# Two-layer cross-attention with routed and shared expert feed-forward blocks

A Trainium2 kernel in raw Bass, and a series of changes to it. Each change is traced through the code, then its result is given.

Five engine programs run in parallel: attention layer L0, its 32-expert feed-forward block, layer L1 and an 8-expert block, with `all_done` drains before layer L1 and before the 8-expert block. Attention is a software pipeline over 16 batches, in which SP spreads bf16 parts of queries and keys over rows of `QS`, PE forms scores, DVE and ACT take maxima and exponentials, and Pool does much of the splitting and the gathers. `X` holds the residual stream in SBUF, while `QSall` is the same memory as `QS` and is reused by both feed-forward blocks. Weights are loaded by DMAs that count on `w_f0`, `w_s0`, `w_f1` and similar semaphores. All ordering is explicit: every DMA adds 16, and readers wait for a full total.

## The inputs

The reference program's inputs, by name, type and shape:

~~~text
x: float32 [16, 128, 256]
ctx_2048: float32 [16, 128, 256]
g_xattn: float32 [2]
g_ffn: float32 [2]
L0_xattn_Wq: float32 [128, 128]
L0_xattn_bq: float32 [128]
L0_xattn_Wk: float32 [128, 128]
L0_xattn_bk: float32 [128]
L0_xattn_Wv: float32 [128, 128]
L0_xattn_bv: float32 [128]
L0_xattn_Wo: float32 [128, 128]
L0_xattn_bo: float32 [128]
L0_ffn_gate_w: float32 [32, 256]
L0_ffn_bias_corr: float32 [32]
L0_ffn_up_w: float32 [32, 128, 256]
L0_ffn_down_w: float32 [32, 256, 128]
L0_ffn_shared_up_w: float32 [512, 256]
L0_ffn_shared_down_w: float32 [256, 512]
L1_xattn_gamma: float32 []
L1_ffn_gate_w: float32 [8, 256]
L1_ffn_expert_gate: float32 [8, 176, 256]
L1_ffn_expert_up: float32 [8, 176, 256]
L1_ffn_expert_down: float32 [8, 256, 176]
L1_ffn_shared_gate: float32 [352, 256]
L1_ffn_shared_up: float32 [352, 256]
L1_ffn_shared_down: float32 [256, 352]
~~~

## The kernel

This version passes the check below. Parts that the changes do not touch are left out, as marked.

~~~python
from contextlib import ExitStack
import numpy as np
import concourse.bass as bass
from concourse import mybir
F32 = mybir.dt.float32
BF16 = mybir.dt.bfloat16
U32 = mybir.dt.uint32
I32 = mybir.dt.int32
ALU = mybir.AluOpType
ACT = mybir.ActivationFunctionType
AX = mybir.AxisListType
P = 128
NB, C, T = 16, 128, 256
E0, H0, CAP, K0 = 32, 128, 128, 4
HS = 512
E1, I1, ISH = 8, 176, 352
EPS = 1e-5
U = 4
GB = 4
NGRP = NB // GB
N_ENGINES = 5
K1 = 2
NT = NB * C * K1 // P + E1 - 1
ROW = T + 2
FAR = 65536.0
HALF = I1 // 2
GATHERS = 8
ZEROS = NT // 3
EARLY, PLACES = 18, 27
TOP = 1e30
TERMS = ((0, 0), (1, 0), (2, 0), (0, 1), (1, 1), (0, 2))
class Waits:
    def __init__(self, engine):
        self.engine = engine
        self.passed = {}
    def wait_ge(self, sem, value):
        if value > self.passed.get(sem.name, 0):
            self.engine.wait_ge(sem, value)
            self.passed[sem.name] = value
class Layer:
    def __init__(self, name, H, R, sem, before=None):
        self.name, self.first, self.H, self.R = name, name == "L0", H, R
        self.NQ, self.NP = H // 4, H // 2
# ... lines 44 to 68 left out
    def steps(self):
        return range(-4 if self.first else -6, NB + 2)
    def where(self, k):
        u = k % self.tiles
        return self.K * u, k // self.tiles
    def ahead(self, t, k):
        n = self.H * t + k + self.lead
        head = n % self.H
        return n // self.H, head ^ 1 if self.tiles == 2 else head, n
    def row_of_max(self, k):
        return 8 * (k % self.tiles) + k // self.tiles
def within(b):
    return 0 <= b < NB
def part_of(m, k):
    return m[:, k, :, :]
def attention_sp(e, w, A, M, loads):
    H, NQ = A.H, A.NQ
    for t in A.steps():
        b0, b1, b2, b4, b5 = t + 4, t + 3, t + 1, t - 1, t - 2
        if within(b0):
            w.wait_ge(A.vt, b0 - U + 1)
            if A.first:
                w.wait_ge(A.kp, b0 - U + 1)
            else:
                w.wait_ge(A.kc, b0 - U + 1)
            e.dma_start(M["Cb"][b0 % U][:, :], M["ctx_d"][:, b0, :]).then_inc(A.ldc[b0 % U], 16)
        def reciprocals():
            w.wait_ge(A.rr, b5 + 1)
            w.wait_ge(A.rb, b5 - 1)
            e.dma_start(M["rT"][b5 % 2][0:H, :], M["rdn"][:, 0:2 * H]).then_inc(A.rT, 16)
        if within(b1):
            QS, parts = M["QS"][b1 % U], M["QKs"][b1 % 2][:, :, :, :].rearrange("p k s t -> p (k s) t")
            w.wait_ge(A.res2, b1 + 1)
            w.wait_ge(A.st, A.NP * (b1 - U + 1))
            for k, (i, j) in enumerate(TERMS):
                x, y = 2 * i, 2 * j + 1
                pair = parts[:, x:y + 1:y - x, :] if y > x else parts[:, x:y - 1 if y else None:y - x, :]
                e.dma_start(QS[k:121 + k:8, :, :, :], pair).then_inc(A.sp[b1 % 2], 16)
                if k == 2 and within(b5):
                    reciprocals()
        elif within(b5):
            reciprocals()
        if within(b4):
            w.wait_ge(A.oe, (NQ // 2) * (b4 + 1))
            w.wait_ge(A.rr, b4)
            e.dma_start(M["dn"][:, 0:2 * H], M["OS"][1:98:32, 0:NQ, :]).then_inc(A.den, 16)
            w.wait_ge(A.pm, b4 - 1)
            e.dma_start(M["on"][b4 % 2][:, :], M["OS"][0:P:NQ, 0:NQ, :]).then_inc(A.num, 16)
        if within(b2):
            w.wait_ge(A.mt, b2 + 1)
            w.wait_ge(A.st, A.NP * (b2 - U + 1))
            e.dma_start(M["QS"][b2 % U][A.K - 1:P:A.K, :, 0, :], M["mxT"][b2 % 2][0:H, :]).then_inc(A.mrow[b2 % 2], 16)
            if b2 > 0:
                loads(e, w, b2 - 1)
        elif t >= NB - 1:
            loads(e, w, t)
def attention_pool(e, w, A, M):
    H = A.H
    for t in A.steps():
        b0, b5, b7 = t + 4, t - 2, t + 6
        Q, S = M["QKc"][b0 % 2], M["QKs"][b0 % 2]
        if within(b0):
            w.wait_ge(A.ve, b0 + 1)
            w.wait_ge(A.xn, b0 - 1)
            e.tensor_tensor(M["rs"][b0 % 2][:, :], M["ve"][b0 % 2][:, :], M["mhalf"][:, :], ALU.pow).then_inc(A.rs, 1)
            if A.first:
                w.wait_ge(A.rs, b0 + 1)
                w.wait_ge(A.kp, b0)
                e.tensor_scalar(M["Xn"][:, :], M["X"][:, b0, :], M["mv"][b0 % 2][:, 0:1], M["rs"][b0 % 2][:, 0:1],
                                ALU.subtract, ALU.mult).then_inc(A.xn, 1)
                w.wait_ge(A.sp[b0 % 2], 96 * ((A.n0 + b0) // 2))
                w.wait_ge(A.kc, b0 + 1)
                e.tensor_copy(part_of(S, 0), Q[:, :, :]).then_inc(A.cut0, 1)
        gathers = range(K0) if not A.first and within(b7) else range(0)
        def gather(k):
            w.wait_ge(A.ca, K0 * (b7 - 2) + k + 1)
            e.indirect_dma_start(
                out=M["GA"][K0 * (b7 % 2) + k], out_offset=None, in_=M["ye_d"],
                in_offset=bass.IndirectOffsetOnAxis(ap=M["GI"][:, b7, k:k + 1], axis=0),
                bounds_check=E0 * CAP - 1, oob_is_err=False).then_inc(A.ga[b7 % 2], 16)
        for k in gathers[0:2]:
            gather(k)
        if within(b0):
            w.wait_ge(A.cut0, b0 + 1)
            e.tensor_tensor(Q[:, :, :], Q[:, :, :], part_of(S, 0), ALU.subtract).then_inc(A.res1, 1)
            if A.first:
                w.wait_ge(A.res1, b0 + 1)
                e.tensor_copy(part_of(S, 1), Q[:, :, :]).then_inc(A.cut1, 1)
        for k in gathers[2:4]:
            gather(k)
        if within(b0):
            w.wait_ge(A.cut1, b0 + 1)
            w.wait_ge(A.res1, b0 + 1)
            e.tensor_tensor(part_of(S, 2), Q[:, :, :], part_of(S, 1), ALU.subtract).then_inc(A.res2, 1)
        if A.first and within(b5):
            w.wait_ge(A.yb, b5 + 1)
            e.tensor_tensor(M["X"][:, b5, :], M["X"][:, b5, :], M["rd"][:, :], ALU.add).then_inc(A.x, 1)
def attention_act(e, w, A, M):
    H, NQ, NP, M1 = A.H, A.NQ, A.NP, M["M1"]
    def rows_out(b):
        w.wait_ge(A.mtT, b + 1)
        w.wait_ge(A.mrow[b % 2], 16 * ((A.n0 + b) // 2))
        e.activation(M["mxT"][b % 2][0:H, :], M1[0:H, 256:512], ACT.Copy).then_inc(A.mt, 1)
# ... lines 172 to 177 left out
    def exponentials(b, m):
        pair = NP * b + m
        w.wait_ge(A.st, pair + 1)
        w.wait_ge(A.pv, pair // 2 - 1)
        e.activation(M["PX"][pair % 4][:, :], M["ST"][pair % 2][:, :], ACT.Exp, scale=A.scale).then_inc(A.exp, 1)
    for t in A.steps():
        b0, b2, b3, b4, b5 = t + 4, t + 1, t, t - 1, t - 2
        Q, S = M["QKc"][b0 % 2], M["QKs"][b0 % 2]
# ... lines 186 to 230 left out
def attention_pe(e, w, A, M):
    H, NQ, NP = A.H, A.NQ, A.NP
    M1, QSs = M["M1"], M["QS"]
    free = [None, 0]
    def bank():
        if free[0] is not None:
            w.wait_ge(free[0], free[1])
    def freed_by(sem, value):
        free[:] = sem, value
    def scores(t, k):
        c, kc, n = A.ahead(t, k)
        def for_maximum(a):
            row, g = A.where(kc)
            QS = QSs[c % U][row:row + A.K - 2, g, :, :]
# ... lines 245 to 281 left out
    def keys_of(b):
        w.wait_ge(A.ldc[b % U], 16 * ((A.n0 + b) // U + 1))
# ... lines 284 to 344 left out
def attention_dve(e, w, A, M):
    H, NQ, M1 = A.H, A.NQ, M["M1"]
    def statistics(b):
        w.wait_ge(M["w_x"], 16)
        if b >= U:
            w.wait_ge(M["w_x2"], 16)
        if not A.first:
            w.wait_ge(A.ca, K0 * (b + 1))
        e.bn_stats(M["st6"][b % 2][:, :], M["X"][:, b, :]).then_inc(A.stat, 1)
        w.wait_ge(A.stat, 2 * b + 1)
        w.wait_ge(A.xn, b - 1)
        e.bn_aggr(M["mv"][b % 2][:, :], M["st6"][b % 2][:, :]).then_inc(A.stat, 1)
        w.wait_ge(A.stat, 2 * b + 2)
        w.wait_ge(A.rs, b - 1)
        e.tensor_scalar(M["ve"][b % 2][:, :], M["mv"][b % 2][:, 1:2], EPS, None, ALU.add).then_inc(A.ve, 1)
# ... lines 360 to 366 left out
    def gathered(b, k):
        xb = M["X"][:, b, :]
        w.wait_ge(A.ga[b % 2], 16 * K0 * (b // 2 + 1))
        w.wait_ge(A.ca, K0 * b + k)
        e.scalar_tensor_tensor(out=xb, in0=M["GA"][K0 * (b % 2) + k], scalar=M["wr"][:, b, k:k + 1], in1=xb,
                               op0=ALU.mult, op1=ALU.add).then_inc(A.ca, 1)
    def reciprocals(b):
        w.wait_ge(A.den, 16 * (A.n0 + b + 1))
        w.wait_ge(A.rT, 16 * (A.n0 + b))
        e.reciprocal(M["rdn"][:, 0:2 * H], M["dn"][:, 0:2 * H]).then_inc(A.rr, 1)
    def normalized(b):
        w.wait_ge(A.num, 16 * (A.n0 + b + 1))
        w.wait_ge(A.rb, b + 1)
        e.tensor_tensor(M["on"][b % 2][:, :], M1[:, 256:512], M["on"][b % 2][:, :], ALU.mult).then_inc(A.on, 1)
# ... lines 381 to 419 left out
class Routed:
    def __init__(self, sem):
        one = lambda what: sem(f"f0_{what}")
        self.bn, self.rs, self.xn, self.row, self.tp, self.xt, self.lg, self.sig = (
            one(w) for w in ("bn", "rs", "xn", "row", "tp", "xt", "lg", "sig"))
        self.dve, self.pos, self.tab = (one(w) for w in ("dve", "pos", "tab"))
        self.up, self.relu, self.sq, self.dn, self.xs, self.xa = (one(w) for w in ("up", "relu", "sq", "dn", "xs", "xa"))
        self.et, self.ex, self.eu, self.er, self.es, self.ed, self.ey = (
            one(w) for w in ("et", "ex", "eu", "er", "es", "ed", "ey"))
        self.sty = [one(f"sty{u}") for u in range(4)]
        self.ga = [one(f"ga{u}") for u in range(GATHERS)]
        self.late = one("late")
        self.again = [one(f"again{u}") for u in range(E0 - PLACES)]
        self.at = {}
def up_chunk(n):
    return n // 4, n % 4
def ffn0_sp(e, w, G, A, M, d):
    w.wait_ge(A.st, A.NP * NB)
    for x in range(EARLY, PLACES):
        e.dma_start(M["EW"][x], M["ew_d"][x, :, :]).then_inc(G.late, 16)
    rows = M["xn_d"].rearrange("(b p) t -> p b t", p=P)
    for g in range(NGRP):
        w.wait_ge(G.xn, GB * g + GB)
        e.dma_start(rows[:, GB * g:GB * g + GB, :], M["XN"][:, GB * g:GB * g + GB, :]).then_inc(G.row, 16)
    for x in range(E0):
        w.wait_ge(G.ey, x + 1)
        e.dma_start(M["ye_d"][CAP * x:CAP * x + CAP, :], M["YE"][x % 4]).then_inc(G.sty[x % 4], 16)
        if x + PLACES < E0:
            w.wait_ge(G.ed, x + 1)
            e.dma_start(M["EW"][x], M["ew_d"][x + PLACES, :, :]).then_inc(G.again[x], 16)
        if x < 2:
            for got in holes(e, M, d, x):
                got.then_inc(G.late, 16)
    w.wait_ge(G.ed, PLACES)
    for n in range(2, U):
        for got in holes(e, M, d, n):
            got.then_inc(G.late, 16)
    w.wait_ge(G.late, 16 * (PLACES - EARLY + 2 * U))
    for k in range(4):
        w.wait_ge(G.sty[k], 16 * E0 // 4)
def ffn0_pool(e, w, G, M):
    for g in range(NGRP):
        w.wait_ge(G.bn, 3 * g + 3)
        e.tensor_tensor(M["frs"][:, GB * g:GB * g + GB], M["fve"][:, GB * g:GB * g + GB], M["mhalf4"][:, :],
                        ALU.pow).then_inc(G.rs, 1)
    w.wait_ge(G.row, 16 * NGRP)
    w.wait_ge(G.dve, G.at["TI"])
    for x in range(E0):
        w.wait_ge(G.et, x - GATHERS + 1)
        e.indirect_dma_start(
            out=M["GX"][x % GATHERS], out_offset=None, in_=M["xn_d"],
            in_offset=bass.IndirectOffsetOnAxis(ap=M["TI"][:, x:x + 1], axis=0),
            bounds_check=NB * C - 1, oob_is_err=False).then_inc(G.ga[x % GATHERS], 16)
def ffn0_pe(e, w, G, A, M):
    BK, XT = M["BK"], M["XT0"]
# ... lines 475 to 515 left out
    def table(q):
# ... lines 517 to 520 left out
        got.then_inc(G.tab, 1)
    w.wait_ge(M["w_f0"], M["n_f0"])
    w.wait_ge(A.exp, A.NP * NB)
    transposed(0)
    for g in range(NGRP):
        if g + 1 < NGRP:
            transposed(g + 1)
        logits(g)
    w.wait_ge(M["w_s0"], M["n_s0"])
    w.wait_ge(A.oe, A.NQ // 2 * NB)
    w.wait_ge(A.yb, NB)
# ... lines 532 to 546 left out
    down(3, 0, 1, 2, 3)
    w.wait_ge(M["w_e"], 16 * EARLY)
    w.wait_ge(G.late, 16 * (PLACES - EARLY))
    for x in range(E0 + 2):
        if x < E0:
            w.wait_ge(G.ga[x % GATHERS], 16 * (x // GATHERS + 1))
            w.wait_ge(G.ex, x - 1)
            for a in range(2):
# ... lines 555 to 558 left out
        if 0 <= y < E0:
# ... lines 560 to 562 left out
            if y >= PLACES:
                w.wait_ge(G.again[y - PLACES], 16)
            for a in range(2):
                got = e.matmul(BK[3 + y % 2][:, 0:P], M["EW"][y % PLACES][:, 128 * a:128 * a + 128],
# ... lines 567 to 569 left out
        if 0 <= y < E0:
# ... lines 571 to 573 left out
            e.matmul(BK[5 + y % 2][:, 0:T], M["EH"][y % 2], M["EW"][y % PLACES][:, 256:512],
                     start=True, stop=True).then_inc(G.ed, 1)
def ffn0_act(e, w, G, M):
    BK = M["BK"]
# ... lines 578 to 605 left out
    for x in range(E0 + 1):
# ... lines 607 to 611 left out
        if 0 <= y < E0:
            w.wait_ge(G.eu, y + 1)
            w.wait_ge(G.ed, y - 1)
            e.activation(M["EH"][y % 2], BK[3 + y % 2][:, 0:P], ACT.Relu).then_inc(G.er, 1)
def route_dve(e, w, G, M):
# ... lines 617 to 619 left out
    def step(got):
        got.then_inc(G.dve, 1)
        done[0] += 1
        w.wait_ge(G.dve, done[0])
# ... lines 624 to 649 left out
    step(e.tensor_scalar(hi1, hi1, 4.0, None, ALU.is_lt))
    step(e.tensor_tensor(v4, v4, g3(hi1).unsqueeze(3).to_broadcast([P, NB, Gr, 4]), ALU.mult))
    step(e.tensor_scalar(sb, sb, 0.0, None, ALU.add))
    for b in range(NB):
# ... lines 654 to 661 left out
    A = Ah[:, E0:E0 + NB * E0]
# ... lines 663 to 673 left out
    w.wait_ge(G.pos, 1)
    step(e.scalar_tensor_tensor(out=flat(key), in0=M["BK"][0], scalar=float(CAP), in1=ae, op0=ALU.min, op1=ALU.add))
    for b in range(NB):
        got = e.max(M["K8"][:, b, :], key[:, b, :])
    step(got)
    ki, ci, ei = M["ki"], M["ci"], M["ei"]
    step(e.tensor_copy(ki, M["K8"][:, :, 0:K]))
    e.tensor_scalar(ci, ki, 255, None, ALU.bitwise_and)
    step(e.tensor_scalar(ei, ki, 8, None, ALU.logical_shift_right))
    numbers = M["iota"][:, 1:E0 + 1].unsqueeze(1).to_broadcast([P, N, E0])
    each = lambda m, n: m.rearrange("p b k -> p (b k)").unsqueeze(2).to_broadcast([P, N, n])
    R, RR, OH = M["R"], M["RR"], M["OC"]
    step(e.tensor_tensor(R, numbers, each(ei, E0), ALU.is_equal))
    e.tensor_scalar(RR[:, :, 0, :], R, M["pcol"][:, 0:1], None, ALU.mult)
    batch = M["iota"][:, 0:NB].unsqueeze(2).to_broadcast([P, NB, K * E0])
    of_batch = lambda m: m.rearrange("p (b k) e -> p b k e", k=K)
    for k in range(K):
        e.tensor_tensor(of_batch(RR[:, :, 1, :])[:, :, k, :], of_batch(R)[:, :, k, :], batch[:, :, 0:E0], ALU.mult)
    at = M["iota"][:, 0:CAP].unsqueeze(1).to_broadcast([P, 16, CAP])
    for q in range(4):
        step(e.tensor_tensor(OH[:, 16 * q:16 * q + 16, :], at, each(ci, CAP)[:, 16 * q:16 * q + 16, :], ALU.is_equal))
        G.at["OH", q] = done[0]
    yield
    tab = M["BK"][7]
    w.wait_ge(G.tab, 4)
    step(e.tensor_scalar(M["TIf"][:, :], tab[:, E0:2 * E0], float(C), None, ALU.mult))
    step(e.tensor_tensor(M["TI"][:, :], M["TIf"][:, :], tab[:, 0:E0], ALU.add))
    G.at["TI"] = done[0]
    wt, val = M["wt"], M["val"]
    step(e.tensor_scalar(M["cf"], ci, float(CAP - 1), None, ALU.min))
    step(e.tensor_scalar(val, ci, float(CAP), None, ALU.is_lt))
    step(e.tensor_scalar(wt, ei, float(CAP), -float(CAP), ALU.mult, ALU.add))
    step(e.tensor_tensor(M["GI"][:, :, :], wt, M["cf"], ALU.add))
    RW = M["RW"]
    step(e.tensor_tensor(RW, of_batch(R), wd.unsqueeze(2).to_broadcast([P, NB, K, E0]), ALU.mult))
    step(e.tensor_reduce(wt, RW, AX.X, ALU.add))
    step(e.tensor_tensor(wt, wt, M["ws"][:, :].unsqueeze(2).to_broadcast([P, NB, K]), ALU.mult))
    step(e.tensor_tensor(wt, wt, val, ALU.mult))
    step(e.tensor_scalar(M["wr"][:, :, :], wt, M["tg"][:, 1:2], 2.5, ALU.mult, ALU.mult))
def ffn0_dve(e, w, G, A, M):
    BK, mv = M["BK"], M["fmv"]
    def statistics(g):
        for b in range(GB * g, GB * g + GB):
            w.wait_ge(A.x, b + 1)
            got = e.bn_stats(M["f6"][:, b, :], M["X"][:, b, :])
        got.then_inc(G.bn, 1)
        w.wait_ge(G.bn, 3 * g + 1)
        for b in range(GB * g, GB * g + GB):
            got = e.bn_aggr(mv[:, b, :], M["f6"][:, b, :])
        got.then_inc(G.bn, 1)
        w.wait_ge(G.bn, 3 * g + 2)
        e.tensor_scalar(M["fve"][:, GB * g:GB * g + GB], mv[:, GB * g:GB * g + GB, 1], EPS, None, ALU.add).then_inc(G.bn, 1)
    def normed_rows(g):
        w.wait_ge(G.rs, g + 1)
        for b in range(GB * g, GB * g + GB):
            e.tensor_scalar(M["XN"][:, b, :], M["X"][:, b, :], mv[:, b, 0:1], M["frs"][:, b:b + 1],
                            ALU.subtract, ALU.mult).then_inc(G.xn, 1)
    w.wait_ge(M["w_z"], 16 * ZEROS)
    w.wait_ge(M["w_f0"], M["n_f0"])
    e.memset(M["Ah"][:, 0:E0], 0.0)
    e.memset(M["S2"][:, 0:2 * E0], 0.0)
    e.memset(M["scb"][:, :, E0:E0 + K0], TOP)
    e.memset(M["onesh"][:, :], 1.0)
    e.tensor_copy(M["beforeh"][:, :], M["before"][:, :])
    e.tensor_scalar(M["eb"][:, :], M["iota"][:, 1:E0 + 1], 2.0 * CAP, None, ALU.mult)
    statistics(0)
    statistics(1)
    for g in range(NGRP):
        normed_rows(g)
        if g + 2 < NGRP:
            statistics(g + 2)
    routing = route_dve(e, w, G, M)
    next(routing)
    for _ in routing:
        pass
    for g in range(NGRP):
        w.wait_ge(G.xs, GB * g + GB)
        x, y = (M[m][:, GB * g:GB * g + GB, :].rearrange("p b t -> p (b t)") for m in ("X", "XN"))
        e.tensor_tensor(x, x, y, ALU.add).then_inc(G.xa, 1)
    for x in range(E0 + 1):
        if x < E0:
            h = M["EH"][x % 2]
            w.wait_ge(G.er, x + 1)
            e.tensor_tensor(h, h, h, ALU.mult).then_inc(G.es, 1)
        y = x - 1
        if 0 <= y < E0:
            w.wait_ge(G.ed, y + 1)
            w.wait_ge(G.sty[y % 4], 16 * (y // 4))
            e.tensor_copy(M["YE"][y % 4], BK[5 + y % 2][:, 0:T]).then_inc(G.ey, 1)
class Sparse:
    def __init__(self, sem, X):
        one = lambda what: sem(f"f1_{what}")
        self.bn, self.rs, self.xn, self.tp, self.xt, self.lg = (one(w) for w in ("bn", "rs", "xn", "tp", "xt", "lg"))
        self.dve, self.sm, self.ex, self.pos, self.scat = (one(w) for w in ("dve", "sm", "ex", "pos", "scat"))
        self.gate, self.up, self.si, self.hu, self.fd, self.fx = (one(w) for w in ("gate", "up", "si", "hu", "fd", "fx"))
        self.ldx, self.sty, self.base = X.sty, [one(f"sty{u}") for u in range(4)], 16 * E0 // 4
        self.th, self.ht, self.ey, self.di, self.dj = (one(w) for w in ("th", "ht", "ey", "di", "dj"))
        self.ldy = self.ldx + [one(f"ldy{u}") for u in range(4)]
        self.ldy_from = [self.base + 16 * len(range(u, NT, 4)) for u in range(4)] + [0] * 4
        self.x, self.st = one("x"), one("st")
        self.at = {}
def flat(m):
    return m[:, :, :].rearrange("p b e -> p (b e)")
SHARED = ((0, 128), (128, 128), (256, 96))
N_SHARED = len(SHARED) * NGRP
def shared_banks(M, n):
    return M["BK"][3 + 2 * (n % 2)], M["BK"][4 + 2 * (n % 2)]
def hidden_slot(g, k):
    return len(SHARED) * (g % 2) + k
def ffn1_pe(e, w, G, M):
    BK, XN, XT = M["BK"], M["XN1"], M["XT1"]
# ... lines 785 to 800 left out
    def shared_hidden(g, k):
        lo, size = SHARED[k]
        n = len(SHARED) * g + k
        gate, up = shared_banks(M, n)
        w.wait_ge(G.xt, 2 * NGRP)
# ... lines 806 to 814 left out
    def shared_down(g):
        w.wait_ge(G.hu, len(SHARED) * (g + 1))
        for b in range(GB):
            n = GB * g + b
# ... lines 819 to 823 left out
    def counts():
# ... lines 825 to 828 left out
        e.matmul(BK[0][:, NB * E1:NB * E1 + E1], M["ones"][:, :], M["C1"][:, NB, :], start=True, stop=True).then_inc(G.pos, 1)
    w.wait_ge(M["w_f1"], M["n_f1"])
    transposed(0)
    for g in range(NGRP):
# ... lines 833 to 850 left out
    for i in range(NT + 3):
        if i < NT:
            w.wait_ge(G.ldx[i % 4], G.base + 16 * (i // 4 + 1))
            w.wait_ge(G.xt, 2 * NGRP + i - 1)
            for a in range(2):
# ... lines 856 to 883 left out
def ffn1_act(e, w, G, M):
    BK = M["BK"]
    for g in range(NGRP):
        w.wait_ge(G.tp, g + 1)
        for a in range(2):
            e.activation(M["XT1"][:, a, 512 * g:512 * g + 512], BK[3 * (g % 2) + a][:, :], ACT.Copy).then_inc(G.xt, 1)
    w.wait_ge(G.sm, 1)
    e.activation(flat(M["pr"]), flat(M["lc"]), ACT.Exp).then_inc(G.ex, 1)
    for g in range(NGRP):
        for k, (lo, size) in enumerate(SHARED):
            n = len(SHARED) * g + k
            w.wait_ge(G.gate, n + 1)
            w.wait_ge(G.fd, GB * (g - 1))
            e.activation(M["HS"][0:size, hidden_slot(g, k), :], shared_banks(M, n)[0][0:size, :], ACT.Silu).then_inc(G.si, 1)
    for i in range(NT + 3):
        if i < NT:
            w.wait_ge(G.tp, NGRP + i + 1)
            w.wait_ge(G.up, N_SHARED + i - 1)
            e.activation(M["XeT1"][i % 2][:, :], BK[2 * (i % 2)][:, 0:T], ACT.Copy).then_inc(G.xt, 1)
        j = i - 1
        if 0 <= j < NT:
            w.wait_ge(G.up, N_SHARED + j + 1)
            w.wait_ge(G.th, j - 1)
            e.activation(M["H1"][j % 2][:, 0:I1], BK[3 + 2 * (j % 2)][:, 0:I1], ACT.Silu).then_inc(G.si, 1)
        j = i - 3
        if 0 <= j < NT:
            w.wait_ge(G.fd, NB + j + 1)
            w.wait_ge(G.sty[j % 4], 16 * (j // 4))
            e.activation(M["YE"][j % 4][:, :], BK[1 if j % 2 else 7][:, 0:T], ACT.Copy).then_inc(G.ey, 1)
def ffn1_pool(e, w, G, M):
    for g in range(NGRP):
        w.wait_ge(G.bn, 3 * g + 3)
        e.tensor_tensor(M["frs"][:, GB * g:GB * g + GB], M["fve"][:, GB * g:GB * g + GB], M["mhalf4"][:, :],
                        ALU.pow).then_inc(G.rs, 1)
    w.wait_ge(M["w_z"], 16 * ZEROS)
    w.wait_ge(G.dve, G.at["SI"])
    w.wait_ge(G.xn, NB)
    for b in range(NB):
        for k in range(K1):
            e.indirect_dma_start(
                out=M["xe1_d"], out_offset=bass.IndirectOffsetOnAxis(ap=M["SI1"][:, b, k:k + 1], axis=0),
                in_=M["XN1"][:, b, :], in_offset=None, bounds_check=NT * P - 1, oob_is_err=False).then_inc(G.scat, 16)
    for i in range(NT):
        w.wait_ge(G.dj, i + 1)
        w.wait_ge(G.ey, i + 1)
        e.indirect_dma_start(
            out=M["yt_d"], out_offset=bass.IndirectOffsetOnAxis(ap=M["DI"][:, i % 4:i % 4 + 1], axis=0),
            in_=M["YE"][i % 4][:, :], in_offset=None, bounds_check=NB * C * K1 - 1, oob_is_err=False
        ).then_inc(G.sty[i % 4], 16)
def route1_steps(e, w, G, M):
    p, lc, rk, OH, A, Cn = M["pr"], M["lc"], M["rk"], M["OH"], M["A1"], M["C1"]
# ... lines 935 to 937 left out
    def step(got):
        got.then_inc(G.dve, 1)
        done[0] += 1
    def last():
        w.wait_ge(G.dve, done[0])
# ... lines 943 to 1066 left out
def ffn1_dve(e, w, G, M):
    BK, mv = M["BK"], M["fmv"]
    def statistics(g):
        for b in range(GB * g, GB * g + GB):
            got = e.bn_stats(M["f6"][:, b, :], M["X"][:, b, :])
        got.then_inc(G.bn, 1)
        w.wait_ge(G.bn, 3 * g + 1)
        for b in range(GB * g, GB * g + GB):
            got = e.bn_aggr(mv[:, b, :], M["f6"][:, b, :])
        got.then_inc(G.bn, 1)
        w.wait_ge(G.bn, 3 * g + 2)
        e.tensor_scalar(M["fve"][:, GB * g:GB * g + GB], mv[:, GB * g:GB * g + GB, 1], EPS, None, ALU.add).then_inc(G.bn, 1)
    def normed_rows(g):
        w.wait_ge(G.rs, g + 1)
        for b in range(GB * g, GB * g + GB):
            e.tensor_scalar(M["XN1"][:, b, 0:T], M["X"][:, b, :], mv[:, b, 0:1], M["frs"][:, b:b + 1],
                            ALU.subtract, ALU.mult).then_inc(G.xn, 1)
    def shared_hidden(n):
# ... lines 1085 to 1089 left out
        e.tensor_tensor(h, shared_banks(M, n)[1][0:size, :], h, ALU.mult).then_inc(G.hu, 1)
    def shared_added(n):
        xb = M["X"][:, n, :]
        w.wait_ge(G.fd, n + 1)
        e.scalar_tensor_tensor(out=xb, in0=BK[1 if n % 2 else 7][:, 0:256], scalar=M["tg"][:, 3:4], in1=xb,
                               op0=ALU.mult, op1=ALU.add).then_inc(G.fx, 1)
# ... lines 1096 to 1116 left out
    for i in range(NT + 3):
        if i < NT:
            x, u = M["XE1"][i % 4], i % 4
            w.wait_ge(G.ldx[u], G.base + 16 * (i // 4 + 1))
            e.scalar_tensor_tensor(out=M["df"][:, u:u + 1], in0=x[:, T + 1:T + 2], scalar=M["ETf"][:, i:i + 1],
                                   in1=x[:, T:T + 1], op0=ALU.not_equal, op1=ALU.subtract).then_inc(G.di, 1)
        j = i - 1
        if 0 <= j < NT:
# ... lines 1125 to 1128 left out
            w.wait_ge(G.di, j + 1)
            w.wait_ge(G.sty[u], 16 * (j // 4))
            e.tensor_scalar(M["DI"][:, u:u + 1], M["df"][:, u:u + 1], FAR, None, ALU.add).then_inc(G.dj, 1)
        j = i - 2
# ... lines 1133 to 1136 left out
    for n in range(NB):
        xb, y = M["X"][:, n, :], M["YT"][n // 8][:, 512 * (n % 8):512 * (n % 8) + 512]
        w.wait_ge(G.ldy[n // 2], G.ldy_from[n // 2] + 16)
        w.wait_ge(G.dve, G.at["w"])
        e.scalar_tensor_tensor(out=xb, in0=y[:, 0:T], scalar=M["w1"][:, n, 0:1], in1=xb,
# ... lines 1142 to 1145 left out
def ffn1_sp(e, w, G, M, out):
    w.wait_ge(G.scat, 16 * NB * K1)
    w.wait_ge(G.dve, G.at["w"])
    for i in range(NT):
        w.wait_ge(G.tp, NGRP + i - 3)
        w.wait_ge(G.di, i - 3)
        e.dma_start(M["XE1"][i % 4], M["xe1_d"][P * i:P * i + P, :]).then_inc(G.ldx[i % 4], 16)
    for u in range(4):
        w.wait_ge(G.sty[u], 16 * len(range(u, NT, 4)))
    w.wait_ge(G.fd, NB)
    yt = M["yt_d"].rearrange("(b c k) t -> c b (k t)", c=P, k=K1)
    for n in range(NB // 2):
        to = M["YT"][n // 4][:, 1024 * (n % 4):1024 * (n % 4) + 1024].rearrange("p (b t) -> p b t", b=2)
        e.dma_start(to, yt[:, 2 * n:2 * n + 2, :]).then_inc(G.ldy[n], 16)
    for n in range(NB // 2):
        w.wait_ge(G.x, 4 * n + 4)
        e.dma_start(out[:, 2 * n:2 * n + 2, :], M["X"][:, 2 * n:2 * n + 2, :]).then_inc(G.st, 16)
    w.wait_ge(G.st, 16 * NB // 2)
N_IOTA = P
def flat32(q):
    return q.rearrange("p n g s t -> p (n g s t)").bitcast(F32)
def allocate(nc, ctx, d):
    sb = lambda name, shape, dt=F32: ctx.enter_context(nc.sbuf_tensor(name, shape, dt))
    M = {}
# ... lines 1170 to 1190 left out
    QS = sb("QS", [P, U, 8, 2, T], BF16)
# ... lines 1192 to 1212 left out
    for nm, shape, dt in (("mhalf4", [P, GB], F32), ("GW", [P, 2, E0], F32),
                          ("SU", [P, 2, HS], F32), ("SD", [P, 4, T], F32), ("RL", [P, 4, 512], F32), ("lt", [P, 8, 8], F32),
                          ("bc", [P, E0], F32), ("iota", [P, N_IOTA], F32), ("GI", [P, NB, K0], U32), ("TI", [P, E0], U32),
                          ("pcol", [P, 1], F32), ("beforeh", [P, P], BF16), ("onesh", [P, P], BF16), ("eb", [P, E0], F32),
                          ("ws", [P, NB], F32), ("wr", [P, NB, K0], F32), ("GW1", [P, 2, E1], F32),
# ... lines 1218 to 1221 left out
                          ("thr", [P, NB], F32), ("tl", [P, 3, E1], F32), ("sl", [P, NB, K1], F32),
                          ("SI1", [P, NB, K1], U32), ("ETf", [P, NT], F32), ("ETi", [P, NT], I32),
                          ("df", [P, 4], F32), ("DI", [P, 4], U32)):
        M[nm] = sb(nm, shape, dt)
    M["ED"] = M["EDs"][0:HALF, :, :, :]
    M["XeT"] = M["on"]
# ... lines 1228 to 1231 left out
    M["EW"] = [gu[:, 512 * k:512 * k + 512] for k in range(11)] + [dd[:, 512 * k:512 * k + 512] for k in range(8)]
    M["EW"] += [M["QSall"][:, 4096 + 512 * k:4608 + 512 * k] for k in range(8)]
    M["rt"] = [OS[:, :, :].rearrange("p a t -> p (a t)")[:, P * k:P * k + P] for k in range(5)]
    M["XT0"] = M["QSall"][:, 0:4096].rearrange("p (a t) -> p a t", a=2)
    M["YE"] = [M["QKc"][k // 2][:, k % 2, :] for k in range(4)]
    M["GA"] = [M["SD"][:, k, :] for k in range(4)] + [M["SU"][:, k // 2, T * (k % 2):T * (k % 2) + T] for k in range(4)]
    M["XN1"] = spare[:, 0:NB * ROW].rearrange("p (b t) -> p b t", b=NB)
    M["XT1"], M["YT"] = M["QSall"][:, 0:4096].rearrange("p (a t) -> p a t", a=2), [
        M["QSall"][:, 4096 * n:4096 * n + 4096] for n in range(2)]
    M["HS"] = M["QSall"][:, 4096:8192].rearrange("p (n t) -> p n t", t=512)
    M["R1"] = [M["big0"][:, 1024 * n:1024 * n + 1024] for n in range(2)]
    M["XE1"] = [M["big1"][:, ROW * n:ROW * n + ROW] for n in range(4)]
    at = 4 * ROW
    for nm, n in (("lc", NB), ("rk", NB), ("A1", NB), ("C1", NB + 1), ("ps", NB + 1), ("OH", NB * K1)):
        M[nm], at = M["big1"][:, at:at + n * E1].rearrange("p (b e) -> p b e", e=E1), at + n * E1
    M["OH"] = M["OH"].rearrange("p (b k) e -> p b k e", k=K1)
    M["XeT1"], M["H1"], M["HT1"] = M["Cb"][0:2], [M["Xn"], M["rd"]], M["on"]
    M["xe1_d"] = nc.dram_tensor("xe1", [NT * P, ROW], F32, kind="Internal").ap()
    M["yt_d"] = nc.dram_tensor("yt", [NB * C * K1, T], F32, kind="Internal").ap()
    M["xn_d"] = nc.dram_tensor("xn", [NB * C, T], F32, kind="Internal").ap()
    M["ye_d"] = nc.dram_tensor("ye", [E0 * CAP, T], F32, kind="Internal").ap()
    M["ew_d"] = d["ew"]
    M["ctx_d"] = d["ctx"].rearrange("b c t -> c b t")
    ps = lambda name, width=512: ctx.enter_context(nc.psum_tensor(name, [P, width], F32))
    S, ST = [ps("S0"), ps("S1")], [ps(f"ST{n}", 1024) for n in range(2)]
    M["S"], M["ST"], M["O"], M["M1"] = S, ST, ps("O"), ps("M1")
    M["BK"] = [S[0][:, :], S[1][:, :]] + [ST[n][:, 512 * k:512 * k + 512] for n in range(2) for k in range(2)]
    M["BK"] += [M["O"][:, :], M["M1"][:, :]]
    return M
def whole(m):
    return m[tuple(slice(None) for _ in m.shape)]
FIRST_LOADS = ("Wq", "Wk", "bq", "bk", "Wv", "ident", "bv", "hbL0", "Wo", "bo", "hbL1", "perm")
FFN0_LOADS = ("GW", "lt", "before", "GW1", "bc", "iota", "pcol")
SHARED_LOADS = ("SU", "SD")
FFN1_LOADS = ("SG", "SP", "SDn", "tok")
EXPERT_LOADS = ("EGU", "ED")
SPREAD_LOADS = {"bv": P, "bc": E0, "iota": N_IOTA}
def load(e, M, d, nm):
    src = d[nm].to_broadcast([P, SPREAD_LOADS[nm]]) if nm in SPREAD_LOADS else d[nm]
    return e.dma_start(whole(M[nm]), src)
def holes(e, M, d, n):
    for k in (6, 7):
        yield e.dma_start(M["QSall"][k:121 + k:8, 2048 * n:2048 * n + 2048], d["hole"].to_broadcast([P // 8, 2048]))
def build(nc, d, out):
    with ExitStack() as ctx:
        M = allocate(nc, ctx, d)
        sem = lambda name: ctx.enter_context(nc.semaphore("s_" + name))
        for nm in ("w_x", "w_x2", "w_w", "w_g", "w_f0", "w_s0", "w_f1", "w_z", "w_e"):
            M[nm] = sem(nm)
        M["n_w"], M["n_f0"], M["n_s0"], M["n_f1"] = (16 * len(x) for x in (FIRST_LOADS, FFN0_LOADS, SHARED_LOADS, FFN1_LOADS + E1 * EXPERT_LOADS))
        hole, filled, gates, gamma = (sem(nm) for nm in ("hole", "filled", "gates", "gamma"))
        stage = sem("stage")
        L0 = Layer("L0", 16, 8, sem)
        L1 = Layer("L1", 8, 16, sem, L0)
        X = Routed(sem)
        G1 = Sparse(sem, X)
        x_in, o_out = d["x"].rearrange("b c t -> c b t"), out.rearrange("b c t -> c b t")
        def all_done(e, w, n):
            e.drain().then_inc(stage, 1)
            w.wait_ge(stage, N_ENGINES * n)
        def early_loads(e, w, n):
            if n < ZEROS:
                w.wait_ge(filled, 1)
                e.dma_start(M["xe1_d"].rearrange("(p r) t -> p r t", p=P)[:, 3 * n:3 * n + 3, :],
                            M["zero"].unsqueeze(1).to_broadcast([P, 3, ROW])).then_inc(M["w_z"], 16)
            if n < EARLY:
                e.dma_start(M["EW"][n], M["ew_d"][n, :, :]).then_inc(M["w_e"], 16)
        def expert_loads(e, w, n):
            if n < E1:
                for nm in EXPERT_LOADS:
                    e.dma_start(M[nm][:, n, :, :], d[nm][:, n, :, :]).then_inc(M["w_f1"], 16)
        def sp_program(e):
            w = Waits(e)
            e.dma_start(M["X"][:, 0:U, :], x_in[:, 0:U, :]).then_inc(M["w_x"], 16)
            e.dma_start(M["graw"][:, :], d["graw"].to_broadcast([P, 5])).then_inc(M["w_g"], 16)
            for nm in FIRST_LOADS:
                load(e, M, d, nm).then_inc(M["w_w"], 16)
            attention_sp(e, w, L0, M, early_loads)
            ffn0_sp(e, w, X, L0, M, d)
            all_done(e, w, 1)
            attention_sp(e, w, L1, M, expert_loads)
            all_done(e, w, 2)
            ffn1_sp(e, w, G1, M, o_out)
        def pool_program(e):
            w = Waits(e)
            attention_pool(e, w, L0, M)
            ffn0_pool(e, w, X, M)
            all_done(e, w, 1)
            attention_pool(e, w, L1, M)
            all_done(e, w, 2)
            ffn1_pool(e, w, G1, M)
        def act_program(e):
            w = Waits(e)
            e.dma_start(M["X"][:, U:NB, :], x_in[:, U:NB, :]).then_inc(M["w_x2"], 16)
            for n in range(U):
                for got in holes(e, M, d, n):
                    got.then_inc(hole, 16)
            for nm in FFN0_LOADS:
                load(e, M, d, nm).then_inc(M["w_f0"], 16)
            for nm in SHARED_LOADS:
                load(e, M, d, nm).then_inc(M["w_s0"], 16)
            for nm in FFN1_LOADS:
                load(e, M, d, nm).then_inc(M["w_f1"], 16)
            w.wait_ge(M["w_g"], 16)
            e.activation(M["tg"][:, :], M["graw"][:, 0:4], ACT.Tanh).then_inc(gates, 1)
            w.wait_ge(M["w_w"], M["n_w"])
            w.wait_ge(gamma, 2)
            attention_act(e, w, L0, M)
            ffn0_act(e, w, X, M)
            all_done(e, w, 1)
            attention_act(e, w, L1, M)
            all_done(e, w, 2)
            ffn1_act(e, w, G1, M)
        def pe_program(e):
            w = Waits(e)
            w.wait_ge(hole, 32 * U)
            w.wait_ge(filled, 1)
            attention_pe(e, w, L0, M)
            ffn0_pe(e, w, X, L0, M)
            all_done(e, w, 1)
            attention_pe(e, w, L1, M)
            all_done(e, w, 2)
            ffn1_pe(e, w, G1, M)
        def dve_program(e):
            w = Waits(e)
            for n in range(2):
                e.memset(M["VA"][n][:, :, :, :], 1.0)
            e.memset(M["ones"][:, :], 1.0)
            e.memset(M["zero"], 0.0).then_inc(filled, 1)
            e.memset(M["mhalf4"][:, :], -0.5)
            e.memset(M["mhalf"][:, :], -0.5)
            w.wait_ge(gates, 1)
            e.tensor_tensor(M["tg"][:, 2:3], M["tg"][:, 2:3], M["graw"][:, 4:5], ALU.mult).then_inc(gamma, 1)
            w.wait_ge(M["w_w"], M["n_w"])
            e.tensor_tensor(M["bog"][:, :], M["bo"][:, :], M["tg"][:, 0:1], ALU.mult).then_inc(gamma, 1)
            attention_dve(e, w, L0, M)
            ffn0_dve(e, w, X, L0, M)
            all_done(e, w, 1)
            attention_dve(e, w, L1, M)
            all_done(e, w, 2)
            ffn1_dve(e, w, G1, M)
        with nc.Block() as block:
            block.vector(dve_program)
            block.sync(sp_program)
# ... lines 1376 to 1378 left out
def orders():
    p = np.arange(128)
    head = lambda k, NQ: NQ * (k % 4) + k // 4
    cx = 16 * head(p % 8, 2) + p // 8
# ... lines 1383 to 1386 left out
def layout(inp):
    a = {k: np.asarray(v) for k, v in inp.items()}
    cx, cq, cv, cw = orders()
    d = {"x": a["x"][:, cx, :], "ctx": a["ctx_2048"][:, cx, :]}
# ... lines 1391 to 1393 left out
    for n in "qk":
        d["b" + n] = a["L0_xattn_b" + n][cq].reshape(128, 1)
    d["bv"] = a["L0_xattn_bv"][cv].reshape(1, 128)
    d["perm"] = np.equal(cw[:, None], cx[None, :]).astype(np.float32)
    d["bo"] = a["L0_xattn_bo"][cx].reshape(128, 1)
    d["graw"] = np.stack([a["g_xattn"][0], a["g_ffn"][0], a["g_xattn"][1], a["g_ffn"][1], a["L1_xattn_gamma"]]).reshape(1, 5)
    d["ident"] = np.eye(128, dtype=np.float32)
    for nm, G, R in (("hbL0", 4, 8), ("hbL1", 2, 16)):
        s = d[nm] = np.zeros((4 * G, 128), np.float32)
        for j in range(4):
            for i in range(R):
                for g in range(G):
                    s[G * j + g, 32 * j + G * i + g] = 1
    up, down = a["L0_ffn_up_w"], a["L0_ffn_down_w"]
    d["ew"] = np.concatenate([up.transpose(0, 2, 1)[:, 0:128], up.transpose(0, 2, 1)[:, 128:256], down.transpose(0, 2, 1)], axis=2)
    halves = lambda w: w.T.reshape(2, 128, -1).transpose(1, 0, 2)
    d["GW"], d["GW1"], d["SU"] = halves(a["L0_ffn_gate_w"]), halves(a["L1_ffn_gate_w"]), halves(a["L0_ffn_shared_up_w"])
    d["SG"], d["SP"] = halves(a["L1_ffn_shared_gate"]), halves(a["L1_ffn_shared_up"])
    d["SD"] = a["L0_ffn_shared_down_w"].T.reshape(4, 128, 256).transpose(1, 0, 2)
    d["SDn"] = np.zeros((3, 128, 256), np.float32)
    d["SDn"].reshape(384, 256)[0:352] = a["L1_ffn_shared_down"].T
    d["SDn"] = d["SDn"].transpose(1, 0, 2)
    g, u = (a["L1_ffn_expert_" + w].transpose(2, 0, 1).reshape(2, 128, 8, 176).transpose(1, 2, 0, 3) for w in ("gate", "up"))
    d["EGU"] = np.concatenate([g, u], axis=3)
    d["ED"] = a["L1_ffn_expert_down"].transpose(2, 0, 1).reshape(2, 88, 8, 256).transpose(1, 2, 0, 3)
    d["tok"] = (FAR - 2.0 * (np.arange(128)[:, None] + 128.0 * np.arange(16)[None, :])).astype(np.float32)
    d["lt"] = np.broadcast_to(np.tril(np.ones((8, 8), np.float32), -1), (128, 8, 8))
    d["iota"] = np.arange(N_IOTA, dtype=np.float32).reshape(1, N_IOTA)
    d["bc"] = a["L0_ffn_bias_corr"].reshape(1, 32)
    d["hole"] = np.tile(np.repeat(np.array([0, 0x3F803F80], np.uint32), 128), 8).view(np.float32).reshape(1, 2048)
    d["pcol"] = np.arange(128, dtype=np.float32).reshape(128, 1)
    d["before"] = np.less(cx[:, None], cx[None, :]).astype(np.float32)
    return {k: np.ascontiguousarray(v) for k, v in d.items()}
def kernel(**inputs):
    import concourse.bacc as bacc
    from concourse.bass_utils import run_bass_kernel_spmd
    nc = bacc.Bacc("TRN2", target_bir_lowering=False, num_devices=1)
    arrays = {f"in_{name}": array for name, array in layout(inputs).items()}
    args = {name[3:]: nc.dram_tensor(name, a.shape, mybir.dt.from_np(a.dtype), kind="ExternalInput").ap()
            for name, a in arrays.items()}
    out = nc.dram_tensor("out", (NB, C, T), F32, kind="ExternalOutput").ap()
    build(nc, args, out)
    r = run_bass_kernel_spmd(nc, [arrays], core_ids=[0])
    got = r.results[0]["out"]
    cx = orders()[0]
    inverse = [int(np.nonzero(cx == c)[0][0]) for c in range(C)]
    return got[:, inverse, :]
~~~

## The check

Each version is built for the chip and then run in the instruction-level simulator with its race detector on. The run must end, and the outputs must be finite and agree with the reference within bounds. A version can fail by a data race (a PSUM bank conflict among them), a semaphore race, a deadlock, NaN or inf, wrong values, a read of memory that it has not written, or a refusal by the build. The simulator fills memory that was never written with NaN and refuses most reads of bytes that still belong to an earlier tile.

## Change 1, to the kernel above

~~~diff
--- before.py
+++ after.py
@@ -685,15 +685,13 @@
     R, RR, OH = M["R"], M["RR"], M["OC"]
     step(e.tensor_tensor(R, numbers, each(ei, E0), ALU.is_equal))
     e.tensor_scalar(RR[:, :, 0, :], R, M["pcol"][:, 0:1], None, ALU.mult)
-    batch = M["iota"][:, 0:NB].unsqueeze(2).to_broadcast([P, NB, K * E0])
     of_batch = lambda m: m.rearrange("p (b k) e -> p b k e", k=K)
-    for k in range(K):
-        e.tensor_tensor(of_batch(RR[:, :, 1, :])[:, :, k, :], of_batch(R)[:, :, k, :], batch[:, :, 0:E0], ALU.mult)
+    batch = M["iota"][:, 0:NB].unsqueeze(2).unsqueeze(3).to_broadcast([P, NB, K, E0])
+    e.tensor_tensor(of_batch(RR[:, :, 1, :]), of_batch(R), batch, ALU.mult)
     at = M["iota"][:, 0:CAP].unsqueeze(1).to_broadcast([P, 16, CAP])
     for q in range(4):
         step(e.tensor_tensor(OH[:, 16 * q:16 * q + 16, :], at, each(ci, CAP)[:, 16 * q:16 * q + 16, :], ALU.is_equal))
         G.at["OH", q] = done[0]
-    yield
     tab = M["BK"][7]
     w.wait_ge(G.tab, 4)
     step(e.tensor_scalar(M["TIf"][:, :], tab[:, E0:2 * E0], float(C), None, ALU.mult))
@@ -742,15 +740,16 @@
         normed_rows(g)
         if g + 2 < NGRP:
             statistics(g + 2)
-    routing = route_dve(e, w, G, M)
-    next(routing)
-    for _ in routing:
-        pass
-    for g in range(NGRP):
+    route_dve(e, w, G, M)
+    def shared_added(g):
         w.wait_ge(G.xs, GB * g + GB)
         x, y = (M[m][:, GB * g:GB * g + GB, :].rearrange("p b t -> p (b t)") for m in ("X", "XN"))
         e.tensor_tensor(x, x, y, ALU.add).then_inc(G.xa, 1)
+    for g in range(NGRP - 1):
+        shared_added(g)
     for x in range(E0 + 1):
+        if x == E0 // 2:
+            shared_added(NGRP - 1)
         if x < E0:
             h = M["EH"][x % 2]
             w.wait_ge(G.er, x + 1)
@@ -1265,6 +1264,8 @@
 SHARED_LOADS = ("SU", "SD")
 FFN1_LOADS = ("SG", "SP", "SDn", "tok")
 EXPERT_LOADS = ("EGU", "ED")
+LATER_LOADS = [("w_f0", nm) for nm in FFN0_LOADS] + [("w_s0", nm) for nm in SHARED_LOADS]
+LATER_LOADS += [("w_f1", nm) for nm in FFN1_LOADS]
 SPREAD_LOADS = {"bv": P, "bc": E0, "iota": N_IOTA}
 def load(e, M, d, nm):
     src = d[nm].to_broadcast([P, SPREAD_LOADS[nm]]) if nm in SPREAD_LOADS else d[nm]
@@ -1296,6 +1297,9 @@
                             M["zero"].unsqueeze(1).to_broadcast([P, 3, ROW])).then_inc(M["w_z"], 16)
             if n < EARLY:
                 e.dma_start(M["EW"][n], M["ew_d"][n, :, :]).then_inc(M["w_e"], 16)
+            if n < len(LATER_LOADS):
+                signal, nm = LATER_LOADS[n]
+                load(e, M, d, nm).then_inc(M[signal], 16)
         def expert_loads(e, w, n):
             if n < E1:
                 for nm in EXPERT_LOADS:
@@ -1322,16 +1326,10 @@
             ffn1_pool(e, w, G1, M)
         def act_program(e):
             w = Waits(e)
-            e.dma_start(M["X"][:, U:NB, :], x_in[:, U:NB, :]).then_inc(M["w_x2"], 16)
             for n in range(U):
                 for got in holes(e, M, d, n):
                     got.then_inc(hole, 16)
-            for nm in FFN0_LOADS:
-                load(e, M, d, nm).then_inc(M["w_f0"], 16)
-            for nm in SHARED_LOADS:
-                load(e, M, d, nm).then_inc(M["w_s0"], 16)
-            for nm in FFN1_LOADS:
-                load(e, M, d, nm).then_inc(M["w_f1"], 16)
+            e.dma_start(M["X"][:, U:NB, :], x_in[:, U:NB, :]).then_inc(M["w_x2"], 16)
             w.wait_ge(M["w_g"], 16)
             e.activation(M["tg"][:, :], M["graw"][:, 0:4], ACT.Tanh).then_inc(gates, 1)
             w.wait_ge(M["w_w"], M["n_w"])
~~~

The change fuses the batch multiply, makes route_dve a plain function, delays the last shared_added, moves the later weight loads from act_program into early_loads, and issues the X[:, U:NB, :] load after holes. Two things are to be checked: whether early_loads is called with every index of LATER_LOADS, and whether no engine needs the last G.xa increment before ffn0_dve reaches x == E0 // 2.

In L0 `attention_sp` steps t from -4 to 17. `loads(e, w, b2 - 1)` runs for b2 = 1 to 15, giving n = 0 to 14, and `loads(e, w, t)` adds 15, 16 and 17. `LATER_LOADS` has 7 + 2 + 4 = 13 entries, so each is issued once. `w_f0` totals 112, `w_s0` 32, and `w_f1` 64 plus 256 from `expert_loads`, which is 320. Each awaited count is the whole total, so passing it means that every load has landed.

`shared_added(3)` waits for `G.xs` at 16, which the kernel above reached before any expert iteration, so the delayed wait needs nothing new. Iterations 0 to 15 need `G.er`, `G.ed` and `G.sty`; the printed waits inside the expert loops that feed these are on `G.ga`, `G.et`, `G.ex`, `G.eu`, `G.ed` and `G.ey`, and on `G.again` only for `y >= PLACES`, and no printed line waits for `G.xa`. `X[:, 12:16, :]` is next read by `statistics` and `gathered` in L1, on DVE itself, after `all_done(e, w, 1)`.

The fused multiply broadcasts `iota[b]` over K and E0, giving each k the same product. One X load still brings `w_x2` to exactly 16.

Verdict: it passes the check.

Result: the version passed the check.

## Change 2, on top of change 1

~~~diff
--- before.py
+++ after.py
@@ -1326,10 +1326,13 @@
             ffn1_pool(e, w, G1, M)
         def act_program(e):
             w = Waits(e)
-            for n in range(U):
-                for got in holes(e, M, d, n):
-                    got.then_inc(hole, 16)
             e.dma_start(M["X"][:, U:NB, :], x_in[:, U:NB, :]).then_inc(M["w_x2"], 16)
+            for nm in FFN0_LOADS:
+                load(e, M, d, nm).then_inc(M["w_f0"], 16)
+            for nm in SHARED_LOADS:
+                load(e, M, d, nm).then_inc(M["w_s0"], 16)
+            for nm in FFN1_LOADS:
+                load(e, M, d, nm).then_inc(M["w_f1"], 16)
             w.wait_ge(M["w_g"], 16)
             e.activation(M["tg"][:, :], M["graw"][:, 0:4], ACT.Tanh).then_inc(gates, 1)
             w.wait_ge(M["w_w"], M["n_w"])
@@ -1342,7 +1345,6 @@
             ffn1_act(e, w, G1, M)
         def pe_program(e):
             w = Waits(e)
-            w.wait_ge(hole, 32 * U)
             w.wait_ge(filled, 1)
             attention_pe(e, w, L0, M)
             ffn0_pe(e, w, X, L0, M)
~~~

The change replaces the holes DMAs in act_program with the FFN0_LOADS, SHARED_LOADS and FFN1_LOADS loads, leaves LATER_LOADS in early_loads, and removes pe_program's wait on hole. Two things are to be checked: whether w_f0, w_s0 and w_f1 reach their awaited counts only once all writes they guard have landed, and whether every QS row that attention_pe reads in L0 has been written.

`early_loads` still issues the 13 `LATER_LOADS`, and `act_program` now issues the same 13 again. `w_f0` can total 224 against an awaited 112, so 112 may mix two loads of one buffer with none of another, and the paired writes are unordered. That is a second fault. SP's first `early_loads` call comes at t = 0 behind `w.wait_ge(A.mt, b2 + 1)`, which asks for the row maxima of two batches, and those come from scores over `QS`. The reads of `QS` are met first.

For each batch SP writes `QS[k:121 + k:8, :, :, :]` for the six `TERMS`: rows 0 to 5 of each eight. The maxima, 16 x 256 values, fill `[A.K - 1:P:A.K, :, 0, :]`, so 128 / K x 8 = 16 and K is 64; they touch rows 63 and 127 alone. Rows 6 and 7 of each eight came from the removed `holes`, and those in `ffn0_sp` run after L0.

`pe_program` now awaits only `filled`, and `for_maximum` takes `row:row + A.K - 2`, that is rows 0 to 61 or rows 64 to 125. Rows 6, 7, 14, 15 and so on lie inside, so PE reads memory never written.

Verdict: it reads memory that it has not written, or goes out of bounds.

Result: the version read memory that it had not written, or went out of bounds.

~~~text
RuntimeError: Attempt to read data for sbuf tensor QS (id: 54) accessed memory that's partially uninitialized
~~~

## Change 3, on top of change 1

~~~diff
--- before.py
+++ after.py
@@ -745,11 +745,7 @@
         w.wait_ge(G.xs, GB * g + GB)
         x, y = (M[m][:, GB * g:GB * g + GB, :].rearrange("p b t -> p (b t)") for m in ("X", "XN"))
         e.tensor_tensor(x, x, y, ALU.add).then_inc(G.xa, 1)
-    for g in range(NGRP - 1):
-        shared_added(g)
     for x in range(E0 + 1):
-        if x == E0 // 2:
-            shared_added(NGRP - 1)
         if x < E0:
             h = M["EH"][x % 2]
             w.wait_ge(G.er, x + 1)
~~~

The change removes both places in ffn0_dve that call shared_added, leaving the function defined and the expert loop otherwise as it was. Two things are to be checked: whether every wait on G.xa can be met, and whether X contains the shared expert's output from XN by the time L1's attention reads it.

`G.xa` is incremented by `e.tensor_tensor(x, x, y, ALU.add).then_inc(G.xa, 1)` inside `shared_added`, four times in the version it starts from and never here; no printed line waits for it. The handover from `ffn0_dve` to L1 is `all_done(e, w, 1)`, where each engine drains and `stage` has to reach 5. DVE's expert loop goes on with `G.er`, `G.ed` and `G.sty`, which ACT, PE and SP supply without the addition. The stage therefore ends.

The addition put `XN` into `X` for four groups of `GB` = 4 batches, all 16 batches. `XN` holds the shared expert's output, built with `SU` and `SD`, and its sum with `X` was made by these calls alone. In L1 `gathered(b, k)` adds `M["GA"][...]` times `M["wr"][:, b, k:k + 1]` for k = 0 to 3, which is the routed experts' part, and `statistics(b)` then reads `X[:, b, :]`.

Every row of `X` thus enters L1 as residual plus routed experts, without the shared expert. All values are written and ordered, so the numbers stay finite, but a whole term is missing from the residual stream that reaches `out`.

Verdict: it gives wrong values.

Result: the version gave wrong values.

~~~text
output 0 (16, 128, 256): relative error 1.054e-01 (under 2e-2 is asked for); farthest at (9, 79, 51): -0.24540603160858154 for 7.343661308288574
~~~
